# A change to a kernel

A Trainium2 kernel in raw Bass. Each change is traced through the code before it is run; then its result is given, and at the end why.

## The inputs

From the reference program:

~~~python
kernel_name = 'mk_vit_tower_d2_tok_img768_r4_24424e'
~~~

The reference program's inputs, by name, type and shape:

~~~text
x: float32 [64, 3, 64, 64]
L0_tok_ln_gamma: float32 [3840]
L0_tok_ln_beta: float32 [3840]
L0_tok_w: float32 [3840, 192]
L0_tok_b: float32 [192]
L0_attn_w_qkv: float32 [192, 576]
L0_attn_b_qkv: float32 [576]
L0_attn_scale: float32 [12]
L0_attn_w_proj: float32 [192, 192]
L0_attn_b_proj: float32 [192]
L0_ffn_gumbel_weights: float32 [3]
L0_ffn_n1l_g: float32 [192]
L0_ffn_n1l_b: float32 [192]
L0_ffn_n1s_g: float32 [192]
L0_ffn_n1s_b: float32 [192]
L0_ffn_w_qkv: float32 [192, 576]
L0_ffn_w_proj: float32 [192, 192]
L0_ffn_b_proj: float32 [192]
L0_ffn_n2l_g: float32 [192]
L0_ffn_n2l_b: float32 [192]
L0_ffn_n2s_g: float32 [192]
L0_ffn_n2s_b: float32 [192]
L0_ffn_w_fc1: float32 [192, 768]
L0_ffn_b_fc1: float32 [768]
L0_ffn_w_fc2: float32 [768, 192]
L0_ffn_b_fc2: float32 [192]
L1_attn_W_attn: float32 [576, 192]
L1_attn_W_out: float32 [192, 192]
L1_attn_lambda_q1: float32 [8]
L1_attn_lambda_k1: float32 [8]
L1_attn_lambda_q2: float32 [8]
L1_attn_lambda_k2: float32 [8]
L1_ffn_Wg: float32 [192, 4]
L1_ffn_bg: float32 [4]
L1_ffn_We: float32 [4, 192, 8]
L1_ffn_be: float32 [4, 8]
L1_ffn_W1: float32 [4, 8, 192, 768]
L1_ffn_b1: float32 [4, 8, 768]
L1_ffn_W2: float32 [4, 8, 768, 192]
L1_ffn_b2: float32 [4, 8, 192]
~~~

## The kernel

This version passes the check below. Parts that the changes do not touch are left out, as marked.

~~~python
from contextlib import ExitStack
import numpy as np
import concourse.bass as bass
from concourse import mybir
from concourse.alu_op_type import AluOpType as ALU
ACT = mybir.ActivationFunctionType
F32 = mybir.dt.float32
U32 = mybir.dt.uint32
I32 = mybir.dt.int32
F16 = mybir.dt.float16
AX_X = mybir.AxisListType.X
P = 128
B, NCH, IMG, PATCH = 64, 3, 64, 16
SIDE = IMG // PATCH
NTOK = SIDE * SIDE
TOK = B * NTOK
T = TOK // P
TB = P // NTOK
D = 192
HC = D // 2
H, HH, HD = 12, 6, 16
# ... lines 22 to 24 left out
HALF = TOK // 2
# ... lines 26 to 28 left out
NSH = 5
NF = NCH * ((PATCH + 2) ** 2 - 4)
FC, FP = 8, P
# ... lines 32 to 34 left out
G, E, KG, KE = 4, 8, 2, 4
NE = G * E
EPS_LN, EPS_GATE = 1e-5, 1e-6
LAMBDA_INIT = 0.8 - 0.6 * float(np.exp(-0.3 * 12))
KSEL = KG * KE
# ... lines 40 to 42 left out
STAGE = 2
REST = D - P
W1N = HID + MC // 2 * P
# ... lines 46 to 51 stand in the diff
        ("tok", "T", 0), ("ln", "A", 0), ("put", "A", 0), ("tok", "T", 1), ("ln", "A", 1), ("xT", "A", 0), ("put", "A", 1), ("qk", "A", (0, 0)),
        ("qk", "A", (0, 1)), ("xT", "A", 1), ("front", "A", (0, 0)), ("front", "A", (0, 1)), ("back", "A", (0, 0)), ("qk", "A", (1, 0)),
        ("back", "A", (0, 1)), ("bias", "A", 0), ("V", "A", 0), ("av", "A", (0, 0)), ("V", "A", 1), ("gumbel", "B", 0), ("av", "A", (0, 1)),
# ... lines 55 to 69 left out
        ("ln", "D", 1), ("probs", "D", 3), ("put", "D", 1), ("heads_add", "D", 1), ("heads_add", "D", 2), ("xT", "D", 1), ("heads_in", "D", 4),
        ("scores", "D", 4), ("heads_out", "D", 3), ("probs", "D", 4), ("heads_add", "D", 3), ("ln", "R", 0), ("heads_in", "D", 5), ("scores", "D", 5),
# ... lines 72 to 79 stand in the diff
             if not (i in (-1, PATCH) and j in (-1, PATCH))]
    moves = [(0, 0), (0, -1), (0, 1), (-1, 0), (1, 0)]
    rows = np.full((NSH, FC * FP), -1, np.int64)
# ... lines 83 to 90 left out
def repeat(ap, axis, n):
    ap = ap.unsqueeze(axis)
    shape = list(ap.shape)
    shape[axis] = n
    return ap.broadcast_to(shape)
def vit_tower(nc, a, out):
    ctx = ExitStack()
    with ctx:
        def sb(name, shape, dtype=F32):
            return ctx.enter_context(nc.sbuf_tensor(name, shape, dtype))
        normed_rows = nc.dram_tensor("normed_rows", (TOK + P, ROWN), F32, kind="Internal").ap()
        sems = {}
        def sem(name):
            if name not in sems:
                sems[name] = ctx.enter_context(nc.semaphore(name))
            return sems[name]
        ident = sb("ident", [P, P])
# ... lines 108 to 111 left out
        tri = sb("tri", [P, E * E])
# ... lines 113 to 130 left out
        weights["D"] = sb("wqkvD", [HC, 2, 3 * D])
        wout = {L: sb(f"wout{L}", [HC, 2, D]) for L in "ABS"}
        wout["D"] = sb("woutD", [P, 2, D])
# ... lines 134 to 144 left out
        picks_rows = sb("picks_rows", [P, T, KSEL], F16)
        iota_wide = sb("iota_wide", [P, P, KSEL], F16)
        iota = sb("iota", [P, P])
        less_tok = sb("less_tok", [P, T])
# ... lines 149 to 154 stand in the diff
        number_u = sb("number_u", [P, 2], U32)
        fetch_u = sb("fetch_u", [P, 2], U32)
        wr = sb("wr", [HC, 2, G + NE])
        route = sb("route", [P, G + NE])
        b2all = sb("b2all", [NE, D])
# ... lines 160 to 163 left out
        tile_hot = zx[:].bitcast(F16).rearrange("p (s a) -> p s a", a=MAXT)
        v_space = sb("v_space", [P, T * D + FC])
        V = v_space[:, 0:T * D].rearrange("p (t d) -> p t d", t=T)
        xT = sb("xT", [HC, 2, TOK])
# ... lines 168 to 172 left out
        numbers = sb("numbers", [P, T + 1])
# ... lines 174 to 182 left out
        def view(parts, n):
            v = arena[0:parts, at[0]:at[0] + n]
            at[0] += n
            return v
# ... lines 187 to 195 left out
        prodV = [view(P, H * H * HD) for _ in range(2)]
# ... lines 197 to 210 left out
        ptbd = [view(P, H * P).rearrange("p (h b i) -> p h b i", h=H, b=TB) for _ in range(3)]
        behind_attention = at[0]
# ... lines 213 to 219 stand in the diff
        sel = view(P, T * NE).rearrange("p (t e) -> p t e", t=T)
        earlier = view(P, (T + 1) * NE).rearrange("p (t e) -> p t e", t=T + 1)
        key = view(P, T * NE).rearrange("p (t e) -> p t e", t=T)
        shift = view(P, NE)
        padding = view(P, MAXT)
# ... lines 225 to 228 left out
        cT = view(NE, T * P).rearrange("p (t x) -> p t x", t=T)
        y = view(P, T * D).rearrange("p (t d) -> p t d", t=T)
        xrow = view(P, T * ROWN).rearrange("p (t n) -> p t n", t=T)
# ... lines 232 to 246 left out
        for which, r_, n_ in (("G", 4, G), ("E", 4 * G, E)):
# ... lines 248 to 251 left out
        def gview(which, part):
            return gparts[which, part]
# ... lines 254 to 258 left out
        def use(b, *key):
            uses[key] = (b, used[b])
            used[b] += 1
        def claim(*key):
            b, k = uses[key]
            if k:
                nc.tensor.wait_ge(free[b], k)
            return bank[b]
        def filled(eng, *key):
            b, k = uses[key]
            eng.wait_ge(full[b], k + 1)
            return bank[b]
        def was_read(eng, *key):
            b, k = uses[key]
            eng.wait_ge(free[b], k + 1)
        def full_of(*key):
            return full[uses[key][0]]
        def free_of(*key):
            return free[uses[key][0]]
        ORDER = tower_order()
        def plan(step, L, n):
# ... lines 280 to 307 left out
            elif step == "fc1":
                half, part, i = n
# ... lines 310 to 316 left out
            elif step == "heads_out":
                use(7, L, "oT", n)
                use(3, L, "proj", n)
            elif step == "norm":
# ... lines 321 to 332 stand in the diff
                    use(1 + q // 2 % 2, "y0", q)
        for entry in ORDER:
            plan(*entry)
        use(3, "landed")
        moe_base = list(used)
        lots = {}
        def load(eng, lot, dst, src):
            lots[lot] = lots.get(lot, 0) + 16
            eng.dma_start(dst, src).then_inc(sem(f"in_{lot}"), 16)
# ... lines 342 to 350 left out
        def expert_start(eng, e, least):
            return eng.value_load(starts[0:1, bass.ds(e, 1)], min_val=least, max_val=MAXT)
        block = ctx.enter_context(nc.Block())
        @block.sync
        def _(sp):
            load(sp, "fold", fold[:], a["fold"])
            for c in range(FC):
                sp.dma_start(w5[:, c], a["w5"][c]).then_inc(sem(f"in_filters{c}"), 16)
                sp.dma_start(xf[:, c], a["xf"][c]).then_inc(sem(f"in_pixels{c}"), 16)
# ... lines 360 to 388 left out
            sp.wait_ge(sem("pad_ready"), 1)
            sp.dma_start(out[TOK:TOK + P, :], padrow[:, 0:D]).then_inc(sem("padding_begun"), 16)
            sp.dma_start(normed_rows[TOK:TOK + P, :], padrow).then_inc(sem("rows_stored"), 16)
            for g, (t0, t1) in enumerate(GROUPS):
# ... lines 393 to 399 stand in the diff
        COL = {"bqkA": 0, "n1l": 4, "n1s": 8, "n2l": 12, "n2s": 16, "scaleA": 20, "bvA": 22}
        @block.gpsimd
        def _(pool):
            step = [0]
            def link(ins):
                step[0] += 1
                ins.then_inc(sem("pool_step"), 1)
                pool.wait_ge(sem("pool_step"), step[0])
# ... lines 408 to 410 left out
            tt = nc.gpsimd.tensor_tensor
            def fold_sums():
                loaded(pool, "fold")
                nc.gpsimd.tensor_copy(cnt_wide[:], repeat(cnt, 2, SQ)).then_inc(sem("cnt_widened"), 1)
# ... lines 415 to 425 left out
            def gumbel():
# ... lines 427 to 440 left out
                for i in range(3):
                    nc.gpsimd.tensor_scalar(out=w2s[i][:], in0=w2[:, :, 0:KEEP[i]], scalar1=gum[:, i:i + 1], scalar2=None, op0=ALU.mult).then_inc(sem("small_weights"), 1)
# ... lines 443 to 454 left out
            def add_bias(L, n):
# ... lines 456 to 461 left out
                for t in range(4 * n, 4 * n + 4):
                    pool.wait_ge(sem(f"normed_{L}"), t + 1)
                    nc.gpsimd.tensor_tensor(out=res[:, t, :], in0=res[:, t, :], in1=by[:], op=ALU.add).then_inc(sem(f"biased_{L}"), 1)
            def weigh(t):
                pool.wait_ge(sem("D_probs"), t + 1)
                was_read(pool, "D", "V", t)
                if t >= 2:
# ... lines 469 to 477 stand in the diff
                if step_name == "tok":
                    tok_rstd(n)
                    if n == 1:
                        clear_values()
                        loaded(pool, "late")
# ... lines 483 to 488 stand in the diff
                    add_bias(L, n)
                elif step_name == "gumbel":
# ... lines 491 to 504 stand in the diff
                    pool.wait_ge(sem("accumulated0"), 16)
# ... lines 506 to 512 stand in the diff
            for n in range(4):
                if n:
# ... lines 515 to 517 left out
                pool.indirect_dma_start(out=mo_stage[:, n % STAGE * ROWN:(n % STAGE + 1) * ROWN], out_offset=None, in_=normed_rows,
                                        in_offset=bass.IndirectOffsetOnAxis(ap=table_u[:, n:n + 1], axis=0)).then_inc(sem("rows_in"), 16)
            pool.wait_ge(sem("sums_begun"), 16 * T)
            pool.wait_ge(sem("landing_known"), 1)
            with pool.Fori(0, pairs) as pair:
                for s in range(2):
# ... lines 524 to 528 left out
                    pool.sem_inc(sem("result_free"), 1)
                    pool.wait_ge(sem("fetch_set"), fetch_set)
                    pool.sem_inc(sem("fetching"), 1)
                    pool.wait_ge(sem("rows_in"), fetched)
                    pool.sem_inc(sem("fetching"), 1)
# ... lines 534 to 536 left out
                    pool.sem_inc(sem("adding"), 1)
                    pool.wait_ge(sem(f"accumulated{1 - s}"), settled)
                    pool.sem_inc(sem("adding"), 1)
                    pool.indirect_dma_start(out=out, out_offset=bass.IndirectOffsetOnAxis(ap=number_u[:, s:s + 1], axis=0),
                                            in_=mo_res[:, s * D:(s + 1) * D], in_offset=None, compute_op=ALU.add).then_inc(sem(f"accumulated{s}"), 16)
            for s in range(2):
                pool.wait_ge(sem(f"accumulated{s}"), pool.snap(pairs * 16 + 16))
                pool.sem_inc(sem("adding"), 1)
            pool.wait_ge(sem("rows_in"), pool.snap(pairs * 32 + 64))
            pool.sem_inc(sem("fetching"), 1)
        @block.scalar
        def _(act):
# ... lines 549 to 554 left out
            def transposed(L, n):
                for k in range(2):
                    ps = filled(act, L, "xT", n, k)
                    dst = xT[:, k, n * HALF:(n + 1) * HALF]
# ... lines 559 to 563 left out
                    ins.then_inc(free_of(L, "xT", n, k), 1)
            def transposed_rows(t0, t1):
                for t in range(t0, t1):
                    ps = filled(act, "R", "xT", t)
                    nc.scalar.activation(xT[:, :, t * P:(t + 1) * P], ps[0:HC, 0:2 * P].rearrange("p (k x) -> p k x", k=2), ACT.Copy).then_inc(free_of("R", "xT", t), 1)
            def gate_exps(g):
                act.wait_ge(sem("gate_shifted"), 2 * g + 1)
                nc.scalar.activation(gview("E", "d"), gview("E", "d"), ACT.Exp).then_inc(sem("gate_exp"), 1)
                act.wait_ge(sem("gate_shifted"), 2 * g + 2)
                nc.scalar.activation(gview("G", "d"), gview("G", "d"), ACT.Exp).then_inc(sem("gate_exp"), 1)
            def number_rows(t0, t1):
                for t in range(t0, t1):
                    act.wait_ge(sem("row_hot"), t + 1)
                    hot = row_hot[:, t, :, :].rearrange("p x k -> p (x k)")
                    nc.scalar.activation(hot, hot, ACT.Copy, scale=less_tok[:, t:t + 1]).then_inc(sem("row_numbers"), 1)
# ... lines 579 to 600 left out
            def exps(L, n, f):
# ... lines 602 to 606 left out
                nc.scalar.activation(p, p, ACT.Exp, scale={"A": 1.0, "B": HD ** -0.5}[L]).then_inc(sem(f"{L}_exp"), 1)
            def attend(L, n, s):
                _, q, _ = attended(n, s)
                if q is not None:
                    ps = filled(act, L, "oT", q)
                    k = turn[L, q]
                    if k >= 2:
                        act.wait_ge(full_of(*by_turn[k - 2][:1], "proj", by_turn[k - 2][1]), uses[by_turn[k - 2][0], "proj", by_turn[k - 2][1]][1] + 1)
                    nc.scalar.activation(oT[:, k % 2, :, :].rearrange("p k x -> p (k x)"), ps[0:HC, 0:2 * P], ACT.Copy).then_inc(free_of(L, "oT", q), 1)
# ... lines 616 to 619 left out
            def hidden(n, part, i):
                for m in range(3 * part, 3 * part + 3):
                    ps = filled(act, "fc1", i, m)
                    nc.scalar.activation(hT[i][:, m, :], ps[:, :], ACT.Gelu, bias=b1_sb[:, m:m + 1]).then_inc(free_of("fc1", i, m), 1)
            def store_qv(t):
# ... lines 625 to 627 left out
                nc.scalar.activation(V[:, t, :], ps[:, 0:D], ACT.Copy).then_inc(free_of("D", "V", t), 1)
            def head_exps(t):
                act.wait_ge(sem("D_shifted"), t + 1)
                nc.scalar.activation(scD[t % 3], scD[t % 3], ACT.Exp, scale=(HD // 2) ** -0.5).then_inc(sem("D_exp"), 1)
            def store_heads(q):
                ps = filled(act, "D", "oT", q)
                if q >= 2:
                    act.wait_ge(full_of("D", "proj", q - 2), uses["D", "proj", q - 2][1] + 1)
                nc.scalar.activation(oT_heads[:, q % 2, :, :].rearrange("p k x -> p (k x)"), ps[:, 0:2 * P], ACT.Copy).then_inc(free_of("D", "oT", q), 1)
            loaded(act, "small")
            act.wait_ge(sem("ones_set"), 2)
            for step_name, L, n in ORDER:
# ... lines 640 to 661 left out
                    store_heads(n)
                elif step_name == "norm":
# ... lines 664 to 671 stand in the diff
                    sums_begin(*GROUPS[n])
            def expert(e, first, end):
                u = e % AHEAD
                if e and e + AHEAD - 1 < NE:
                    act.wait_ge(full[0], first + moe_base[0])
                    load_expert(act, (u + AHEAD - 1) % AHEAD, e + AHEAD - 1)
                b1 = mo_w2[u][:, MC * D:W2N]
                act.wait_ge(sem(f"in_expert{u}"), 32 * (e // AHEAD + 1))
                with act.Fori(first, end) as i:
                    act.wait_ge(full[0], i + moe_base[0])
                    for m in range(MC):
                        act.wait_ge(full[2 + m], i + (moe_base[2 + m] + 1))
                        nc.scalar.activation(mo_hT[:, m, :], bank[2 + m][:, 0:P], ACT.Gelu, bias=b1[:, m:m + 1]).then_inc(free[2 + m], 1)
            act.wait_ge(sem("table_ready"), 1)
            first, end = expert_start(act, 0, 0), expert_start(act, 1, 1)
            for e in range(NE):
                after = expert_start(act, e + 2, 1) if e + 2 <= NE else None
                expert(e, first, end)
                first, end = end, after
        @block.vector
        def _(dve):
            step = [0]
            def link(ins):
                step[0] += 1
                ins.then_inc(sem("dve_step"), 1)
                dve.wait_ge(sem("dve_step"), step[0])
            tt, ts, stt = nc.vector.tensor_tensor, nc.vector.tensor_scalar, nc.vector.scalar_tensor_tensor
            loaded(dve, "fold")
            nc.vector.tensor_copy(weff[:, :, D:D + 1], cnt.unsqueeze(2)).then_inc(sem("means_column"), 1)
            for c in range(FC):
                dve.wait_ge(sem(f"in_filters{c}"), 16)
                ins = ts(out=weff[:, c, 0:D], in0=w5[:, c, 0, :], scalar1=gamma5[:, 0, c:c + 1], scalar2=None, op0=ALU.mult)
                for v in range(NSH):
# ... lines 705 to 714 left out
                    if v < NSH - 1:
                        dve.wait_ge(sem("dve_step"), step[0])
# ... lines 717 to 761 left out
            STREAMS = {"A": (h, xn), "z": (h, z), "B": (z, xn), "M": (z, xn), "D": (h, xn)}
            def layernorm(L, n):
                src, dst = STREAMS[L]
                dve.wait_ge(sem("ln_rstd"), ln[L, n])
                for t in range(4 * n, 4 * n + 4):
                    ts(out=dst[:, t, :], in0=src[:, t, :], scalar1=mv[:, t, 0:1], scalar2=rstd[:, t:t + 1],
                       op0=ALU.subtract, op1=ALU.mult).then_inc(sem(f"normed_{L}"), 1)
# ... lines 769 to 774 left out
            def softmax_front(L, n, f):
# ... lines 776 to 778 left out
                if L == "A":
                    stt(out=p, in0=sc, scalar=cols_sb[:, COL["scaleA"] + f:COL["scaleA"] + f + 1], in1=repeat(selfmask[:], 1, IB), op0=ALU.mult, op1=ALU.add).then_inc(free_of(L, "score", n, f), 1)
# ... lines 781 to 783 left out
                tt(out=p, in0=sc, in1=repeat(smx[:, f, :], 2, NTOK), op=ALU.subtract).then_inc(sem("A_shifted") if L == "A" else free_of(L, "score", n, f), 1)
            def softmax_back(L, n, f):
# ... lines 786 to 789 left out
                tt(out=p, in0=p, in1=repeat(srec[:, f, :], 2, NTOK), op=ALU.mult).then_inc(sem(f"{L}_probs"), 1)
            def attend(L, n, s):
                res = {"A": h, "B": z}[L]
                t, _, p = attended(n, s)
                if t is not None:
                    ps = filled(dve, L, "PT", t)
                    k = turn[L, t]
                    if k >= 3:
                        dve.wait_ge(full_of(*by_turn[k - 3][:1], "oT", by_turn[k - 3][1]), uses[by_turn[k - 3][0], "oT", by_turn[k - 3][1]][1] + 1)
                    src = ps[:, 0:D].rearrange("p (h i) -> p h i", i=NTOK)
                    tt(out=ptbd[k % 3], in0=repeat(src, 2, TB),
                       in1=repeat(repeat(blockmask[:], 1, H), 3, NTOK), op=ALU.mult).then_inc(free_of(L, "PT", t), 1)
                if p is not None:
                    dve.wait_ge(sem(f"biased_{L}"), p + 1)
                    ps = filled(dve, L, "proj", p)
                    tt(out=res[:, p, :], in0=ps[:, 0:D], in1=res[:, p, :], op=ALU.add).then_inc(free_of(L, "proj", p), 1)
            def add_ffn(t):
                dve.wait_ge(sem("biased_M"), t + 1)
                ps = filled(dve, "fc2", t)
                tt(out=z[:, t, :], in0=ps[:, 0:D], in1=z[:, t, :], op=ALU.add).then_inc(free_of("fc2", t), 1)
                was_read(dve, "fc2", t)
                link(tt(out=h[:, t, :], in0=z[:, t, :], in1=h[:, t, :], op=ALU.add))
            def find_lambda():
# ... lines 813 to 820 left out
                link(tt(out=lam[:, 4:5], in0=lam[:, 3:4], in1=lam[:, 2:3], op=ALU.subtract))
                link(ts(out=lam[:, 5:6], in0=lam[:, 4:5], scalar1=LAMBDA_INIT, scalar2=None, op0=ALU.subtract))
                link(ts(out=lam[:, 7:8], in0=lam[:, 5:6], scalar1=1.0 - LAMBDA_INIT, scalar2=None, op0=ALU.mult))
                link(nc.vector.memset(headfac[:], 1.0))
# ... lines 825 to 838 stand in the diff
                chosen, d, mx = gview(which, "sel"), gview(which, "d"), gview(which, "mx")
                dve.wait_ge(sem("gate_exp"), order)
                link(tt(out=d, in0=d, in1=chosen, op=ALU.mult))
# ... lines 842 to 845 left out
            def normalize_rows(n):
                dve.wait_ge(sem("ln_rstd"), ln["R", n])
                for t in range(*GROUPS[n]):
                    ts(out=xrow[:, t, 0:D], in0=h[:, t, :], scalar1=mv[:, t, 0:1], scalar2=rstd[:, t:t + 1],
                       op0=ALU.subtract, op1=ALU.mult).then_inc(sem("normed_R"), 1)
            def gates(g, t0, t1):
# ... lines 852 to 857 stand in the diff
                tt(out=lgG[:, 0:R, :], in0=lg[:, :, 0:G], in1=repeat(route[:, 0:G], 1, R), op=ALU.add)
                tt(out=lgE.rearrange("p (r g) e -> p r (g e)", r=R), in0=lg[:, :, G:G + NE], in1=repeat(route[:, G:G + NE], 1, R), op=ALU.add).then_inc(free_of("logit", g), 1)
                was_read(dve, "logit", g)
                choose_top("E", lgE, R * G, E, KE)
                choose_top("G", lgG, R, G, KG)
# ... lines 863 to 872 stand in the diff
                        link(ins)
                ins.then_inc(sem("chosen"), 1)
            def slots(g, t0, t1):
                R = t1 - t0
                ps = filled(dve, "place", g)
                place = ps[:, 0:R * NE].rearrange("p (t e) -> p t e", t=R)
                mine = key[:, t0:t1, :]
                tt(out=mine, in0=place, in1=repeat(slot1[:], 1, R), op=ALU.add).then_inc(free_of("place", g), 1)
                was_read(dve, "place", g)
                link(tt(out=mine, in0=mine, in1=sel[:, t0:t1, :], op=ALU.mult))
                choose(t0, t1)
                link(ts(out=slots_u[:, t0:t1, :], in0=slots_u[:, t0:t1, :], scalar1=P - 1, scalar2=None, op0=ALU.bitwise_and))
# ... lines 885 to 894 stand in the diff
                for t in range(t0, t1):
                    ins = nc.vector.max(out=top8[:, t, :], in_=key[:, t, :])
                link(ins)
                link(ts(out=slots_u[:, t0:t1, :], in0=top8[:, t0:t1, :], scalar1=1.0, scalar2=None, op0=ALU.subtract))
            def build_table():
# ... lines 900 to 903 left out
                link(tt(out=key, in0=key, in1=earlier[:, 0:T, :], op=ALU.add))
                rows_hot(*GROUPS[1])
                dve.wait_ge(sem("row_hot"), T)
                choose(0, T)
# ... lines 908 to 922 stand in the diff
                was_read(dve, "counts")
                link(tt(out=tilecmp, in0=repeat(tiles_f[:, 0, :], 2, T - 1), in1=repeat(steps[:], 1, NE), op=ALU.is_gt))
                link(nc.vector.reduce_sum(tiles_f[:, 1, :], tilecmp, AX_X))
                link(ts(out=tiles_f[:, 1, :], in0=tiles_f[:, 1, :], scalar1=1.0, scalar2=None, op0=ALU.add))
# ... lines 927 to 933 left out
                nc.vector.memset(starts[:, 0:1], 0).then_inc(sem("table_ready"), 1)
            def head_scores(t):
# ... lines 936 to 940 left out
                tt(out=pr, in0=repeat(k, 1, H), in1=repeat(q, 2, H), op=ALU.mult).then_inc(free_of("D", "qk", t), 1)
# ... lines 942 to 946 left out
                tt(out=sc3, in0=sc3, in1=repeat(mx, 2, H), op=ALU.subtract).then_inc(sem("D_shifted"), 1)
            def head_probs(q):
# ... lines 949 to 951 left out
                link(nc.vector.reduce_sum(mx, sc3, AX_X))
                link(nc.vector.reciprocal(mx, mx))
# ... lines 954 to 960 stand in the diff
                tt(out=h[:, q, :], in0=ps[:, 0:D], in1=h[:, q, :], op=ALU.add).then_inc(free_of("D", "proj", q), 1)
            for step_name, L, n in ORDER:
# ... lines 963 to 971 left out
                elif step_name == "bias":
                    loaded(dve, "small")
                    ps = filled(dve, "bias")
                    tt(out=bias["A"][:], in0=ps[:, 0:D], in1=bias["A"][:], op=ALU.add).then_inc(free_of("bias"), 1)
                    was_read(dve, "bias")
                    dve.sem_inc(sem("bias_made"), 1)
# ... lines 978 to 993 left out
                elif step_name == "norm":
                    normalize_rows(n)
                elif step_name == "gates":
# ... lines 997 to 1002 stand in the diff
                    build_table()
            ps = filled(dve, "landed")
            nc.vector.tensor_copy(landed[:], ps[0:1, 0:P]).then_inc(free_of("landed"), 1)
# ... lines 1006 to 1011 left out
            dve.sem_inc(sem("landing_known"), 1)
# ... lines 1013 to 1017 left out
                nc.vector.tensor_copy(mo_x[:, 0:D], mo_stage[:, bass.ds(i % STAGE * ROWN, D)]).then_inc(sem("rows_staged"), 1)
            def take_columns(i):
                dve.wait_ge(full[1], i + (moe_base[1] + 1))
# ... lines 1021 to 1026 stand in the diff
                first = dve.value_load(starts[0:1, bass.ds(e, 1)], min_val=0, max_val=MAXT - 1)
                end = dve.value_load(starts[0:1, bass.ds(e + 1, 1)], min_val=1, max_val=MAXT)
                with dve.Fori(first, end) as i:
# ... lines 1030 to 1035 left out
                    nc.vector.tensor_copy(fetch_u[:, bass.ds(half, 1)], table_u[:, bass.ds(ahead, 1)]).then_inc(sem("fetch_set"), 1)
                    dve.wait_ge(full[0], summing)
                    ts(out=mo_new[:, bass.ds(new, D)], in0=bank[0][:, 0:D], scalar1=mo_gates[:, bass.ds(gate, 1)], scalar2=None, op0=ALU.mult).then_inc(free[0], 1)
                    dve.sem_inc(sem("scaling"), 1)
                    dve.wait_ge(sem("result_free"), added)
                    dve.sem_inc(sem("scaling"), 1)
# ... lines 1042 to 1045 left out
        def _(pe):
            mm = nc.tensor.matmul
            pe.wait_ge(sem("ones_set"), 2)
            def tokenize():
# ... lines 1050 to 1060 left out
                def square_columns(t0, t1):
                    for t in range(t0, t1):
                        q, at = t // 2 * SQ, t % 2 * P
                        mm(bank[t][:, D + 1:D + 2], square_rows[q:q + 1, at:at + P], ones[q:q + 1, 0:1], start=False, stop=True, skip_group_check=True).then_inc(full_of("tok", t), 1)
# ... lines 1065 to 1123 left out
            def attend(L, n, s):
# ... lines 1125 to 1131 left out
                if q is not None:
# ... lines 1133 to 1139 left out
                    ins.then_inc(full_of(L, "oT", q), 1)
                if p is not None:
# ... lines 1142 to 1148 left out
                    ins.then_inc(full_of(L, "proj", p), 1)
            def make_bias():
# ... lines 1151 to 1155 left out
                ins.then_inc(full_of("bias"), 1)
            def hidden(n, part, i):
# ... lines 1158 to 1162 left out
                for m in range(3 * part, 3 * part + 3):
# ... lines 1164 to 1166 left out
                    ins.then_inc(full_of("fc1", i, m), 1)
            def ffn_out(t):
# ... lines 1169 to 1181 left out
                ins.then_inc(full_of("fc2", t), 1)
            def heads_in(t):
# ... lines 1184 to 1187 left out
                for name, c0, c1 in (("qk", 0, 2 * D), ("V", 2 * D, 3 * D)):
                    ps = claim("D", name, t)
                    for k in range(2):
# ... lines 1191 to 1197 stand in the diff
                for b in range(H):
                    r = b % 2 * REST
                    ins = mm(ps[r:r + REST, P:2 * P], prodV[q % 2][:, b * D + P:(b + 1) * D], ident[:], start=(b < 2), stop=(b >= H - 2))
                ins.then_inc(full_of("D", "oT", q), 1)
                was_read(pe, "D", "oT", q)
                ps = claim("D", "proj", q)
                for k in range(2):
# ... lines 1205 to 1221 stand in the diff
                    loaded(pe, "late")
                pe.wait_ge(sem("chosen"), g + 1)
                ps = claim("place", g)
                mm(ps[:, 0:(t1 - t0) * NE], ones[:], earlier[:, t0:t1, :], start=True, stop=False)
                mm(ps[:, 0:(t1 - t0) * NE], prefix[:], sel[:, t0:t1, :], start=False, stop=True).then_inc(full_of("place", g), 1)
            def sums_begin(t0, t1):
                pe.wait_ge(sem("chosen"), GROUPS.index((t0, t1)) + 1)
                ps = claim("cT", t0)
                for t in range(t0, t1):
                    ins = nc.tensor.transpose(ps[0:NE, (t - t0) * P:(t - t0 + 1) * P], xrow[:, t, D:ROWN], ident[:])
                ins.then_inc(full_of("cT", t0), 1)
                was_read(pe, "cT", t0)
# ... lines 1234 to 1241 stand in the diff
                elif step_name == "xT":
                    transposes(L, n)
# ... lines 1244 to 1258 left out
                    heads_in(n)
                elif step_name == "heads_out":
# ... lines 1261 to 1280 stand in the diff
            pe.wait_ge(sem("first_tiles"), 1)
            mm(ps[0:1, 0:P], first_f[:, NE:NE + 1], ident[:], start=True, stop=True).then_inc(full_of("landed"), 1)
            def transpose_rows(i):
                pe.wait_ge(sem("rows_staged"), i + 1)
# ... lines 1285 to 1291 stand in the diff
                u = e % AHEAD
                w1e = mo_w1[u]
                w2e = mo_w2[u][:, 0:MC * D].rearrange("p (m d) -> p m d", m=MC)
                pe.wait_ge(sem(f"in_expert{u}"), 32 * (e // AHEAD + 1))
                with pe.Fori(first, end) as i:
                    pe.wait_ge(free[1], i + (moe_base[1] + 1))
                    for m in range(MC):
                        mm(bank[2 + m][:, 0:P], w1e[:, m * P:(m + 1) * P], mo_xT[:, 0, :], start=True, stop=False)
                    for m in range(MC):
                        r, c = m % 2 * REST, HID + m // 2 * P
                        mm(bank[2 + m][:, 0:P], w1e[r:r + REST, c:c + P], mo_xT[r:r + REST, 1, :], start=False, stop=True).then_inc(full[2 + m], 1)
                    transpose_rows(i + 1)
                    pe.wait_ge(free[0], i + moe_base[0])
                    for m in range(MC):
                        pe.wait_ge(free[2 + m], i + (moe_base[2 + m] + 1))
                        ins = mm(bank[0][:, 0:D], mo_hT[:, m, :], w2e[:, m, :], start=(m == 0), stop=(m == MC - 1))
# ... lines 1308 to 1317 stand in the diff
    import concourse.bacc as bacc
    from concourse.bass_utils import run_bass_kernel_spmd
    f32 = np.float32
    i = {k: np.asarray(v) for k, v in inputs.items()}
    order, rows = pixel_layout()
# ... lines 1323 to 1356 left out
    arr["iota"] = np.tile(np.arange(P, dtype=f32)[None], (P, 1))
# ... lines 1358 to 1360 left out
    arr["tri"] = np.tile(np.where(np.arange(E)[None, :] < np.arange(E)[:, None], 0.0, np.finfo(f32).tiny).astype(f32).reshape(1, E * E), (P, 1))
# ... lines 1362 to 1380 left out
~~~

## The check

Each version is built for the chip and then run in the instruction-level simulator with its race detector on. The run must end, and the outputs must be finite and agree with the reference within bounds. A version can fail by a data race, a semaphore race, a deadlock, NaN or inf, wrong values, a read of memory that it has not written, or a refusal by the build. The simulator fills memory that was never written with NaN and refuses most reads of bytes that still belong to an earlier tile. The race detector takes semaphore waits and drains, with what follows from them, as order. Queue order serves between TensorE's matmuls and transposes, except in the row-tile case below; on another engine it does not order a compute instruction's write after an earlier compute instruction's read, whatever the distance. It also counts as data races, when nothing orders them, two engines on one PSUM bank and 32-partition quadrant, reads included; two matmuls from different row tiles of one tiling mode into one bank and quadrant; and two Pool instructions in which different Q7 cores both read or both write the same 16 partitions, the cores being counted from each operand's start partition. A wait on an engine's compute instruction covers its earlier compute instructions. Most reads of SBUF or PSUM bytes last written under another tensor's name are refused, padding included.

## Change 1, to the kernel above

~~~diff
--- before.py
+++ after.py
@@ -46,6 +46,10 @@
 ROWN = D + NE
 MAXT = KSEL * T + NE
 GROUPS = ((0, 4), (4, 8))
+WEIGH = 4
+FIRST = 16
+CELL = E * E + E
+PACK, PACKED = 3, (NE + 1) // 3
 NEG = -1.0e30
 def tower_order():
     return [
@@ -72,8 +76,8 @@
         ("heads_in", "D", 6), ("heads_in", "D", 7), ("heads_out", "D", 4), ("norm", "R", 0), ("scores", "D", 6), ("probs", "D", 5),
         ("scores", "D", 7), ("heads_out", "D", 5), ("probs", "D", 6), ("heads_add", "D", 4), ("heads_out", "D", 6), ("probs", "D", 7),
         ("heads_add", "D", 5), ("gates", "R", 0), ("heads_out", "D", 7), ("heads_add", "D", 6), ("heads_add", "D", 7), ("ln", "R", 1),
-        ("begin", "R", 0), ("norm", "R", 1), ("gates", "R", 1), ("slots", "R", 0), ("slots", "R", 1), ("counts", "R", 0), ("begin", "R", 1),
-        ("table", "R", 0),
+        ("places", "R", 0), ("slots", "R", 0), ("norm", "R", 1), ("hot", "R", (0, 2)), ("gates", "R", 1), ("rows", "R", (0, 2)), ("begin", "R", 0),
+        ("places", "R", 1), ("hot", "R", (2, 4)), ("rows", "R", (2, 4)), ("slots", "R", 1), ("counts", "R", 0), ("begin", "R", 1), ("table", "R", 0),
     ]
 def pixel_layout():
     order = [(c, i, j) for c in range(NCH) for i in range(-1, PATCH + 1) for j in range(-1, PATCH + 1)
@@ -149,6 +153,7 @@
         row_hot = sb("row_hot", [P, T, P, KSEL], F16)
         table_u = sb("table_u", [P, MAXT + 8], U32)
         starts = sb("starts", [P, NE + 2], I32)
+        packed = sb("packed", [1, 2, PACKED], I32)
         landed = sb("landed", [1, P], I32)
         first_f = sb("first_f", [P, NE + 1])
         parity = sb("parity", [1, P], I32)
@@ -213,7 +218,7 @@
         at[0] = behind_heads
         hT = [view(P, MC * HALF).rearrange("p (m t) -> p m t", m=MC) for _ in range(3)] + [hT_large]
         at[0] = behind_heads
-        cmpa = view(P, 4 * NE * E)
+        cmpa = view(P, 4 * G * CELL + 4 * G * G)
         gwork = view(P, 2 * 4 * (G + NE) + 4 * (1 + G))
         lgG = view(P, 4 * G).rearrange("p (r e) -> p r e", e=G)
         lgE = view(P, 4 * NE).rearrange("p (r e) -> p r e", e=E)
@@ -321,12 +326,13 @@
                 for q in range(*GROUPS[n]):
                     use(q % 2, "R", "xT", q)
                 use(2, "logit", n)
-            elif step == "slots":
-                use(2, "place", n)
+            elif step == "places":
+                use(4, "place", n)
             elif step == "counts":
-                use(2, "counts")
+                use(4, "counts")
             elif step == "table":
-                use(0, "table")
+                use(0, "table", 0)
+                use(5, "table", 1)
             elif step == "begin":
                 use(0, "cT", GROUPS[n][0])
                 for q in range(*GROUPS[n], 2):
@@ -393,7 +399,7 @@
                 sp.wait_ge(sem("chosen"), g + 1)
                 sp.dma_start(normed_rows[t0 * P:t1 * P, :].rearrange("(t p) n -> p t n", p=P), xrow[:, t0:t1, :]).then_inc(sem("rows_stored"), 16)
                 for t in range(t0, t1):
-                    sp.wait_ge(sem("sums_added"), t // 2 + 1)
+                    was_read(sp, "y0", t - t % 2)
                     sp.dma_start(out[t * P:(t + 1) * P, :], y[:, t, :]).then_inc(sem("sums_begun"), 16)
             sp.wait_ge(sem("padding_begun"), 16)
             sp.wait_ge(sem("sums_begun"), 16 * T)
@@ -469,9 +475,13 @@
                     pool.wait_ge(full_of("D", "oT", t - 2), uses["D", "oT", t - 2][1] + 1)
                 p = peff[t % 2].rearrange("p (a b) -> p b a", a=H)
                 v = V[:, t, :].rearrange("p (b x) -> p b x", x=HD)
-                nc.gpsimd.tensor_tensor(out=prodV[t % 2].rearrange("p (b a x) -> p b a x", a=H, x=HD), in0=repeat(p, 3, HD), in1=repeat(v, 2, H), op=ALU.mult).then_inc(sem("D_weighed"), 1)
+                o = prodV[t % 2].rearrange("p (b a x) -> p b a x", a=H, x=HD)
+                for b in range(0, H, H // WEIGH):
+                    s = slice(b, b + H // WEIGH)
+                    nc.gpsimd.tensor_tensor(out=o[:, s], in0=repeat(p[:, s], 3, HD), in1=repeat(v[:, s], 2, H), op=ALU.mult).then_inc(sem("D_weighed"), 1)
             def zero_rows():
                 was_read(pool, "fc2", T - 1)
+                nc.gpsimd.memset(cmpa[:, 0:4 * G * CELL], 0.0).then_inc(sem("compare_clear"), 1)
                 nc.gpsimd.memset(padrow, 0.0).then_inc(sem("pad_ready"), 1)
             fold_sums()
             for step_name, L, n in ORDER:
@@ -483,6 +493,8 @@
                         nc.gpsimd.tensor_copy(iota_wide[:], repeat(iota[:], 2, KSEL)).then_inc(sem("iota_widened"), 1)
                 elif step_name == "ln":
                     ln_rstd(L, n)
+                    if L == "R" and n == 0:
+                        zero_rows()
                 elif step_name == "put" and L in "BM":
                     add_bias(L, n)
                 elif step_name == "V" and L == "A":
@@ -491,14 +503,14 @@
                     gumbel()
                 elif step_name == "probs":
                     weigh(n)
-                elif step_name == "slots" and n == 0:
-                    zero_rows()
-                elif step_name == "begin":
-                    for t in range(*GROUPS[n], 2):
-                        was_read(pool, "y0", t)
-                        nc.gpsimd.tensor_tensor(out=y[:, t:t + 2, :], in0=y[:, t:t + 2, :], in1=h[:, t:t + 2, :], op=ALU.add).then_inc(sem("sums_added"), 1)
             loaded(pool, "late")
             link(nc.gpsimd.tensor_copy(number_u[:, 0:1], numbers[:, T:T + 1]))
+            pool.wait_ge(sem("table_ready"), 1)
+            by_place = starts[0:1, 0:NE + 1].rearrange("p (j k) -> p k j", k=PACK)
+            link(nc.gpsimd.tensor_scalar(out=packed[:, 0, :], in0=by_place[:, 1, :], scalar1=float(P), scalar2=None, op0=ALU.mult))
+            link(nc.gpsimd.tensor_tensor(out=packed[:, 0, :], in0=packed[:, 0, :], in1=by_place[:, 0, :], op=ALU.add))
+            link(nc.gpsimd.tensor_scalar(out=packed[:, 1, :], in0=by_place[:, 2, :], scalar1=float(P * P), scalar2=None, op0=ALU.mult))
+            nc.gpsimd.tensor_tensor(out=packed[:, 1, :], in0=packed[:, 1, :], in1=packed[:, 0, :], op=ALU.add).then_inc(sem("starts_packed"), 1)
             pool.wait_ge(sem("padding_begun"), 16)
             for s in range(2):
                 if s:
@@ -506,7 +518,6 @@
                 pool.indirect_dma_start(out=out, out_offset=bass.IndirectOffsetOnAxis(ap=number_u[:, 0:1], axis=0),
                                         in_=padrow[:, 0:D], in_offset=None, compute_op=ALU.add).then_inc(sem(f"accumulated{s}"), 16)
             pool.wait_ge(sem("accumulated1"), 16)
-            pool.wait_ge(sem("table_ready"), 1)
             pairs = pool.value_load(starts[0:1, NE + 1:NE + 2], min_val=1, max_val=MAXT // 2)
             pool.wait_ge(sem("table_built"), 1)
             pool.wait_ge(sem("rows_stored"), 16 * (len(GROUPS) + 1))
@@ -664,8 +675,8 @@
                     transposed_rows(*GROUPS[n])
                 elif step_name == "gates":
                     gate_exps(n)
-                elif step_name == "slots" and n == 0:
-                    number_rows(*GROUPS[0])
+                elif step_name == "rows":
+                    number_rows(*n)
                 elif step_name == "table":
                     number_rows(*GROUPS[1])
                 elif step_name == "begin":
@@ -825,14 +836,28 @@
                 link(ts(out=headfac[:, 1, :], in0=headfac[:, 1, :], scalar1=lam[:, 7:8], scalar2=None, op0=ALU.mult))
                 link(ts(out=headfac[:, 0, :], in0=headfac[:, 0, :], scalar1=1.0 - LAMBDA_INIT, scalar2=None, op0=ALU.mult))
             def choose_top(which, lg, R, n, k):
-                a4 = cmpa[:, 0:R * n * n].rearrange("p (r a b) -> p r a b", a=n, b=n)
-                other, own = repeat(lg, 2, n), repeat(lg, 3, n)
                 chosen, d, mx = gview(which, "sel"), gview(which, "d"), gview(which, "mx")
                 link(nc.vector.reduce_max(mx, lg, AX_X))
                 tt(out=d, in0=lg, in1=repeat(mx, 2, n), op=ALU.subtract).then_inc(sem("gate_shifted"), 1)
-                link(tt(out=a4, in0=other, in1=own, op=ALU.subtract))
-                least = tri[:].rearrange("p (a b) -> p a b", b=E)[:, 0:n, 0:n]
-                link(tt(out=a4, in0=a4, in1=repeat(least, 1, R), op=ALU.is_ge))
+                if which == "E":
+                    cells = cmpa[:, 0:R * CELL]
+                    flat = lg.rearrange("p r e -> p (r e)")
+                    for w in (n // 2, n // 4, n // 8):
+                        pairs = flat.rearrange("p (q s w) -> p q s w", s=2, w=w)
+                        low, high = pairs[:, :, 0, :], pairs[:, :, 1, :]
+                        block = cells.rearrange("p (q x) -> p q x", x=2 * w * (n + 1))
+                        below = block[:, :, w * n:2 * w * n].rearrange("p q (a b) -> p q a b", b=n)[:, :, :, 0:w]
+                        above = block[:, :, 0:w * n].rearrange("p q (a b) -> p q a b", b=n)[:, :, :, w:2 * w]
+                        tt(out=below, in0=repeat(low, 2, w), in1=repeat(high, 3, w), op=ALU.is_ge)
+                        ins = tt(out=above, in0=repeat(high, 2, w), in1=repeat(low, 3, w), op=ALU.is_gt)
+                    link(ins)
+                    a4 = cells.rearrange("p (r x) -> p r x", x=CELL)[:, :, 0:n * n].rearrange("p r (a b) -> p r a b", b=n)
+                else:
+                    a4 = cmpa[:, 4 * G * CELL:4 * G * CELL + R * n * n].rearrange("p (r a b) -> p r a b", a=n, b=n)
+                    other, own = repeat(lg, 2, n), repeat(lg, 3, n)
+                    link(tt(out=a4, in0=other, in1=own, op=ALU.subtract))
+                    least = tri[:].rearrange("p (a b) -> p a b", b=E)[:, 0:n, 0:n]
+                    link(tt(out=a4, in0=a4, in1=repeat(least, 1, R), op=ALU.is_ge))
                 link(nc.vector.reduce_sum(chosen, a4, AX_X))
                 link(ts(out=chosen, in0=chosen, scalar1=float(k), scalar2=None, op0=ALU.is_lt))
             def top_gates(which, R, n, order):
@@ -852,6 +877,7 @@
                 R = t1 - t0
                 if g == 0:
                     loaded(dve, "late")
+                    dve.wait_ge(sem("compare_clear"), 1)
                     link(nc.vector.memset(earlier[:, 0, :], 0.0))
                 ps = filled(dve, "logit", g)
                 lg = ps[:, 0:R * (G + NE)].rearrange("p (r e) -> p r e", r=R)
@@ -863,10 +889,9 @@
                 top_gates("E", R * G, E, 2 * g + 1)
                 top_gates("G", R, G, 2 * g + 2)
                 for name, dst in (("sel", sel[:, t0:t1, :]), ("d", xrow[:, t0:t1, D:ROWN])):
-                    for q in range(R):
-                        ins = tt(out=dst[:, q, :].rearrange("p (g e) -> p g e", g=G), in0=gview("E", name)[:, q * G:(q + 1) * G, :],
-                                 in1=repeat(gview("G", name)[:, q, :], 2, E), op=ALU.mult)
-                    link(ins)
+                    ins = tt(out=dst.rearrange("p r (g e) -> p r g e", g=G), in0=gview("E", name).rearrange("p (r g) e -> p r g e", r=R),
+                             in1=repeat(gview("G", name), 3, E), op=ALU.mult)
+                link(ins)
                 for t in range(t0, t1):
                     ins = tt(out=earlier[:, t + 1, :], in0=earlier[:, t, :], in1=sel[:, t, :], op=ALU.add)
                     if t < t1 - 1:
@@ -885,10 +910,8 @@
                 if g == 0:
                     link(ts(out=less_tok[:], in0=numbers[:, 0:T], scalar1=float(TOK), scalar2=None, op0=ALU.subtract))
                 link(nc.vector.tensor_copy(picks_rows[:, t0:t1, :], slots_u[:, t0:t1, :]))
-                if g == 0:
-                    dve.wait_ge(sem("iota_widened"), 1)
-                    rows_hot(t0, t1)
             def rows_hot(t0, t1):
+                dve.wait_ge(sem("iota_widened"), 1)
                 for t in range(t0, t1):
                     tt(out=row_hot[:, t, :, :], in0=iota_wide[:], in1=repeat(picks_rows[:, t, :], 1, P), op=ALU.is_equal).then_inc(sem("row_hot"), 1)
             def choose(t0, t1):
@@ -908,15 +931,19 @@
                 link(ts(out=slots_u[:], in0=slots_u[:], scalar1=7, scalar2=None, op0=ALU.logical_shift_right))
                 link(nc.vector.tensor_copy(picks[:], slots_u[:]))
                 tiles = picks[:].rearrange("p t k -> p (t k)")
+                tt(out=tile_hot[:, :, 0:FIRST], in0=repeat(iota[:, 0:FIRST], 1, T * KSEL), in1=repeat(tiles, 2, FIRST), op=ALU.is_equal).then_inc(sem("tile_hot"), 1)
                 for c in range(4):
                     s = slice(c * 2 * KSEL, (c + 1) * 2 * KSEL)
-                    tt(out=tile_hot[:, s, :], in0=repeat(iota[:, 0:MAXT], 1, 2 * KSEL), in1=repeat(tiles[:, s], 2, MAXT), op=ALU.is_equal).then_inc(sem("tile_hot"), 1)
+                    tt(out=tile_hot[:, s, FIRST:MAXT], in0=repeat(iota[:, FIRST:MAXT], 1, 2 * KSEL), in1=repeat(tiles[:, s], 2, MAXT - FIRST), op=ALU.is_equal).then_inc(sem("tile_hot"), 1)
+                    if c == 2:
+                        number_tokens(0, 0, FIRST)
+                        dve.sem_inc(sem("table_built"), 1)
                 nc.vector.tensor_copy(table_u[:, MAXT:MAXT + 8], numbers[:, T:T + 1].broadcast_to([P, 8]))
-                ps = filled(dve, "table")
-                link(ts(out=padding, in0=ps[:, 0:MAXT], scalar1=0.0, scalar2=numbers[:, 0:1], op0=ALU.is_equal, op1=ALU.mult))
-                stt(out=table_u[:, 0:MAXT], in0=ps[:, 0:MAXT], scalar=float(TOK), in1=padding, op0=ALU.add, op1=ALU.add).then_inc(free_of("table"), 1)
-                was_read(dve, "table")
-                dve.sem_inc(sem("table_built"), 1)
+            def number_tokens(part, c0, c1):
+                ps = filled(dve, "table", part)
+                link(ts(out=padding[:, c0:c1], in0=ps[:, 0:c1 - c0], scalar1=0.0, scalar2=numbers[:, 0:1], op0=ALU.is_equal, op1=ALU.mult))
+                stt(out=table_u[:, c0:c1], in0=ps[:, 0:c1 - c0], scalar=float(TOK), in1=padding[:, c0:c1], op0=ALU.add, op1=ALU.add).then_inc(free_of("table", part), 1)
+                was_read(dve, "table", part)
             def count_tiles():
                 ps = filled(dve, "counts")
                 nc.vector.tensor_copy(tiles_f[:, 0, :], ps[:, 0:NE]).then_inc(free_of("counts"), 1)
@@ -954,7 +981,7 @@
                 link(tt(out=mx, in0=mx, in1=headfac[:].rearrange("p s h -> p (s h)"), op=ALU.mult))
                 link(tt(out=sc3, in0=sc3, in1=repeat(mx, 2, H), op=ALU.mult))
                 if q >= 2:
-                    dve.wait_ge(sem("D_weighed"), q - 1)
+                    dve.wait_ge(sem("D_weighed"), WEIGH * (q - 1))
                 tt(out=peff[q % 2], in0=sc[:, 0:H * H], in1=sc[:, H * H:2 * H * H], op=ALU.add).then_inc(sem("D_probs"), 1)
             def add_heads(q):
                 ps = filled(dve, "D", "proj", q)
@@ -997,6 +1024,8 @@
                     gates(n, *GROUPS[n])
                 elif step_name == "slots":
                     slots(n, *GROUPS[n])
+                elif step_name == "hot":
+                    rows_hot(*n)
                 elif step_name == "counts":
                     count_tiles()
                 elif step_name == "table":
@@ -1021,6 +1050,7 @@
                 nc.vector.tensor_copy(mo_xT.rearrange("p k t -> p (k t)"), bank[1][:, 0:2 * P]).then_inc(free[1], 1)
             dve.wait_ge(sem("table_ready"), 1)
             stage_rows(0)
+            number_tokens(1, FIRST, MAXT)
             take_columns(0)
             stage_rows(1)
             with dve.Fori(0, NE) as e:
@@ -1191,7 +1221,7 @@
                         ins = mm(ps[:, 0:c1 - c0], xT[:, k, t * P:(t + 1) * P], W[:, k, c0:c1], start=(k == 0), stop=(k == 1))
                     ins.then_inc(full_of("D", name, t), 1)
             def heads_out(q):
-                pe.wait_ge(sem("D_weighed"), q + 1)
+                pe.wait_ge(sem("D_weighed"), WEIGH * (q + 1))
                 ps = claim("D", "oT", q)
                 for b in range(H):
                     mm(ps[:, 0:P], prodV[q % 2][:, b * D:b * D + P], ident[:], start=(b == 0), stop=(b == H - 1))
@@ -1205,17 +1235,19 @@
                     ins = mm(ps[:, 0:D], oT_heads[:, q % 2, k, :], wout["D"][:, k, :], start=(k == 0), stop=(k == 1))
                 ins.then_inc(full_of("D", "proj", q), 1)
             def logits(g, t0, t1):
-                for t in range(t0, t1):
-                    pe.wait_ge(sem("normed_R"), t + 1)
-                    ps = claim("R", "xT", t)
-                    for k in range(2):
-                        ins = nc.tensor.transpose(ps[0:HC, k * P:(k + 1) * P], xrow[:, t, k * HC:(k + 1) * HC], ident[:])
-                    ins.then_inc(full_of("R", "xT", t), 1)
-                ps = claim("logit", g)
-                for t in range(t0, t1):
-                    was_read(pe, "R", "xT", t)
-                    for k in range(2):
-                        ins = mm(ps[:, (t - t0) * (G + NE):(t - t0 + 1) * (G + NE)], xT[:, k, t * P:(t + 1) * P], wr[:, k, :], start=(k == 0), stop=(k == 1))
+                logit = claim("logit", g)
+                for t in range(t0, t1 + 1):
+                    if t < t1:
+                        pe.wait_ge(sem("normed_R"), t + 1)
+                        ps = claim("R", "xT", t)
+                        for k in range(2):
+                            ins = nc.tensor.transpose(ps[0:HC, k * P:(k + 1) * P], xrow[:, t, k * HC:(k + 1) * HC], ident[:])
+                        ins.then_inc(full_of("R", "xT", t), 1)
+                    if t > t0:
+                        q = t - 1
+                        was_read(pe, "R", "xT", q)
+                        for k in range(2):
+                            ins = mm(logit[:, (q - t0) * (G + NE):(q - t0 + 1) * (G + NE)], xT[:, k, q * P:(q + 1) * P], wr[:, k, :], start=(k == 0), stop=(k == 1))
                 ins.then_inc(full_of("logit", g), 1)
             def places(g, t0, t1):
                 if g == 0:
@@ -1234,8 +1266,13 @@
                 for t in range(t0, t1, 2):
                     ps = claim("y0", t)
                     for q in range(2):
-                        ins = mm(ps[:, q * D:(q + 1) * D], cT[:, t + q, :], b2all[:], start=True, stop=True)
+                        was_read(pe, "D", "proj", t + q)
+                    mm(ps[:, 0:2 * D], ident[:], h[:, t:t + 2, :].rearrange("p t d -> p (t d)"), start=True, stop=False)
+                    for q in range(2):
+                        ins = mm(ps[:, q * D:(q + 1) * D], cT[:, t + q, :], b2all[:], start=False, stop=(q == 1))
                     ins.then_inc(full_of("y0", t), 1)
+            def three_starts(j):
+                return pe.value_load(packed[0:1, 1, j:j + 1], min_val=0, max_val=MAXT * (P * P + P + 1))
             for step_name, L, n in ORDER:
                 if step_name == "tok" and n == 0:
                     tokenize()
@@ -1261,20 +1298,25 @@
                     heads_out(n)
                 elif step_name == "norm":
                     logits(n, *GROUPS[n])
-                elif step_name == "slots":
+                elif step_name == "places":
                     places(n, *GROUPS[n])
                 elif step_name == "counts":
                     mm(claim("counts")[:, 0:NE], ones[:], earlier[:, T, :], start=True, stop=True).then_inc(full_of("counts"), 1)
                 elif step_name == "table":
-                    pe.wait_ge(sem("table_ready"), 1)
-                    tile_starts = [expert_start(pe, e, min(e, 1)) for e in range(18)]
-                    ps = claim("table")
+                    pe.wait_ge(sem("starts_packed"), 1)
+                    held = [three_starts(j) for j in range(8)]
+                    ps = claim("table", 0)
+                    pe.wait_ge(sem("row_numbers"), T)
+                    pe.wait_ge(sem("tile_hot"), 1)
+                    for q in range(T * KSEL):
+                        ins = mm(ps[:, 0:FIRST], row_hot[:, q // KSEL, :, q % KSEL], tile_hot[:, q, 0:FIRST], start=(q == 0), stop=(q == T * KSEL - 1))
+                    ins.then_inc(full_of("table", 0), 1)
+                    ps = claim("table", 1)
                     for c in range(4):
-                        pe.wait_ge(sem("row_numbers"), 2 * c + 2)
-                        pe.wait_ge(sem("tile_hot"), c + 1)
+                        pe.wait_ge(sem("tile_hot"), c + 2)
                         for q in range(c * 2 * KSEL, (c + 1) * 2 * KSEL):
-                            ins = mm(ps[:, 0:MAXT], row_hot[:, q // KSEL, :, q % KSEL], tile_hot[:, q, :], start=(q == 0), stop=(q == T * KSEL - 1))
-                    ins.then_inc(full_of("table"), 1)
+                            ins = mm(ps[:, 0:MAXT - FIRST], row_hot[:, q // KSEL, :, q % KSEL], tile_hot[:, q, FIRST:MAXT], start=(q == 0), stop=(q == T * KSEL - 1))
+                    ins.then_inc(full_of("table", 1), 1)
                 elif step_name == "begin":
                     sums_begin(*GROUPS[n])
             ps = claim("landed")
@@ -1285,7 +1327,10 @@
                 for k in range(2):
                     ins = nc.tensor.transpose(bank[1][:, k * P:(k + 1) * P], mo_x[:, k * P:(k + 1) * P], ident[:])
                 ins.then_inc(full[1], 1)
-            tile_starts += [expert_start(pe, e, 1) for e in range(18, 25)]
+            held += [three_starts(j) for j in range(8, PACKED)]
+            def tile_start(e):
+                v = held[e // PACK]
+                return pe.snap(v % P if e % PACK == 0 else v // P % P if e % PACK == 1 else v // (P * P))
             pe.wait_ge(free[1], moe_base[1])
             transpose_rows(0)
             def expert(e, first, end):
@@ -1308,10 +1353,11 @@
                     ins.then_inc(full[0], 1)
             for m in range(MC):
                 pe.wait_ge(free[2 + m], moe_base[2 + m])
+            first = tile_start(0)
             for e in range(NE):
-                if e + 2 >= 25 and e + 2 <= NE:
-                    tile_starts.append(expert_start(pe, e + 2, 1))
-                expert(e, tile_starts[e], tile_starts[e + 1])
+                end = tile_start(e + 1)
+                expert(e, first, end)
+                first = end
         for k, v in lots.items():
             assert v == LOT[k], (k, v)
 def kernel(**inputs):
~~~

### Trace

1. The hunks in order.
 - Constants: WEIGH=4, FIRST=16, CELL=72, PACK=3, PACKED=33//3=11.
 - ORDER tail: adds "places", "hot" and "rows", and moves "begin" 0.
 - New SBUF `packed` [1,2,11] I32.
 - `cmpa` grows from 4·32·8=1024 to 4·4·72+64=1216 floats.
 - plan: "place" and "counts" move to bank 4; "table" splits into bank 0 and bank 5.
 - sync: y is stored after `was_read(sp, "y0", ...)`.
 - pool: `weigh` in four pieces, cmpa memset, `zero_rows` moved, y+h add removed, starts packed.
 - scalar: `number_rows` keyed on "rows".
 - vector: pairwise E comparison, gates product in one op, `rows_hot` split, table in two parts.
 - PE: D_weighed scaled, logits pipelined, h added by identity matmul, starts unpacked from registers.

2. ORDER. Does each engine still do its share in a consistent order? The tail is gates0, ..., ln R1, places0, slots0, norm1, hot(0,2), gates1, rows(0,2), begin0, places1, hot(2,4), rows(2,4), slots1, counts, begin1, table. PE does places0 (needs chosen≥1 from gates0), norm1 (normed_R), begin0, places1, counts, begin1, table. DVE does slots0, norm1, hot(0,2), gates1, hot(2,4), slots1. PE norm1 waits only on DVE normalize_rows, which follows slots0, which waits for places0. ACT "norm" does transposed_rows and "gates" does gate_exps; rows(0,2) waits for row_hot≥2, made before gates1. No cycle appears. Then number_rows(4,8) at "table" needs row_hot from build_table; PE waits `row_numbers` ≥ 8 = 4+4. Counts agree.

3. Bank 4 for places: use order is place0, place1, counts, with claims in the same order. Bank 2 still serves logit0, then logit1. Begin uses bank 0 for cT and banks 1 or 2 for y0: `1 + q // 2 % 2` gives y0(0) bank 1, y0(2) bank 2, y0(4) bank 1, y0(6) bank 2. plan walks ORDER, so use numbers follow program order: norm1 takes R xT 4..7 on banks 0/1 and logit1 on bank 2 before begin0. PE claims in that order too. In `logits`, `claim("logit", g)` now precedes the transposes; logit1's claim waits for bank 2's earlier use, logit0, read in gates0. That is earlier DVE work, so it closes.

4. Does pipelining break accumulation? For t=t0..t1, transpose t goes to bank t%2, then matmuls for t-1 go to bank 2. `claim` for t waits for the previous reader of that bank (xT t-2, or earlier). ACT reads each in turn. `start=(k == 0)` on disjoint columns clears bits only after earlier groups finished; PE order keeps each pair adjacent to itself with transposes on another bank. Correct.

5. Moe counters. `moe_base = list(used)` now includes the changed counts; banks 0, 1 and 2+m are based on it. Bank 5 has the "table",1 use, claimed by PE in "table" and released by DVE in `number_tokens(1,...)`, placed after `stage_rows(0)` and before `take_columns(0)`. PE waits `free[2 + m] ≥ moe_base[2 + m]` before expert matmuls, so bank 5 (m=3) waits for that read. PE before it: `free[1] ≥ moe_base[1]`, transpose_rows(0), which waits rows_staged≥1 from stage_rows(0). DVE then runs number_tokens(1), needing full table 1, issued before. No deadlock. stage_rows(0) needs rows_in, from Pool gathers of `table_u[:, n]`, n=0..3, after `table_built`. Those columns lie in 0..15, written in part 0 at c==2. `was_read(dve,"table",0)` precedes `sem_inc(table_built)`. Good. PE's "landed" follows on bank 3; DVE's filled("landed") follows build_table.

6. Does the part 0 read deadlock? At c==2, DVE waits full table 0. PE's part 0 needs tile_hot≥1, row_numbers≥8 and starts_packed≥1. starts_packed needs table_ready, made by count_tiles or the middle of build_table; the line `nc.vector.memset(starts[:, 0:1], 0).then_inc(sem("table_ready"), 1)` is at the end of count_tiles, which runs before "table". Pool reaches the packing after its loop, waiting table_ready. ACT's number_rows(4,8) needs row_hot from `rows_hot(*GROUPS[1])`, before choose. PE "begin" 1 precedes table and waits on ACT only. Closed.

7. Tile columns. Can columns 4..15 be read while part 1 is being written? Part 1 writes 16..MAXT on DVE; loop copies `fetch_u ← table_u[ahead]` on DVE later, after `was_read`. `table_u[:, MAXT:]` copy predates. MAXT = 8·8+32=96. PSUM columns fit a bank. tile_hot count: 1 then 2..5; PE waits c+2. Part 0 writes a strided [.., 0:16] f16 slice and is matched by the matmul. `first_f`/landing lines are unaltered.

8. `number_tokens` is defined after the call site inside build_table, but as a closure in the same function called later; it resolves. `padding[:, c0:c1]` link order holds. `scalar2=numbers[:,0:1]` unchanged.

9. Pool packing. `starts[0:1, 0:33].rearrange("p (j k) -> p k j", k=3)` gives [1,3,11]; value j = s[3j]+128·s[3j+1]+16384·s[3j+2]. Max 96·16513=1,585,248 < 2^24, so fp32 is exact, and integer add is exact. int32 with float scalar multiply: exact products. Are all 33 entries written before? starts index NE=32 inclusive is read by the old expert_start for e up to NE, so yes. Does table_ready cover them? A wait on an engine's compute instruction covers its earlier compute instructions, and the old readers relied on the same semaphore. Pool instruction reads on partition 0 with link waits between. Last instruction incs starts_packed. The tensor_scalar at `packed[:,1]` is linked before the final add.

10. PE decode: `v % P`, `v // P % P`, `v // (P*P)`; with powers of two on nonnegative values. E.g. s=5,6,7: 5+768+114688=115461; %128=5; //128=902, %128=6; //16384=7. Correct. Old code gave min_val 1 for the ends; now bounds start at 0 for the expression. Fori(first,end) accepts runtime values; earlier min e≥1 was given for ends, possibly to satisfy a check or to know a nonempty loop. ACT gives 0 for the first and 1 for the rest; DVE gives 0 for every `first` and 1 for every `end`. Does Fori demand end>0 statically? The printed lines do not show. Register count: 11 held plus `first`, `end` against up to 25 earlier, smaller. `pe.snap` per expert takes a register each; 33 snaps could accumulate, as the prior version carried 33 tile_starts with late loads, suggesting release with liveness.

11. compare_clear. cmpa memset by Pool in `zero_rows` after ln R0, waiting `was_read(pool,"fc2",T-1)`. cmpa lies at behind_heads, aliasing hT of the FFN "B"/M stage. hT reads by PE for fc2 complete once fc2 7 is filled and read. But the name: arena is one tensor, views share it. Between fc2 and D, do others use this space? The names after behind_heads include hT and the gate views; D attention buffers sit before behind_heads. hT is used only in the FFN. padrow's memset was already in zero_rows under the same wait, and its position after `at[0] = behind_heads` is left out. Moving zero_rows earlier, at ln R0, which precedes later D heads: could padrow alias D buffers? xrow is written by norm R0 in the middle of D heads, so that zone is already free of D buffers then. But Pool weigh runs afterwards; only extra delay. gview "gwork" is separate.

12. Diagonal and gaps: E uses block strides. For w=4: pair block is 2·4·9=72 = CELL; below at offset 36..72 as (a 4, b 8) cols 0:4; row a at 36+8a, which should be row 4+a at 32+8a with column shift 4: address 36+8a+x = row 4+a, column 4+x. Above: offset 8a+4+x = row a, column 4+x. Both write columns 4..7?

13. Check the operands. Below, rows 4..7, should compare against columns 0..3, at 32+8a+x. The address 36+8a+x read with row pitch 8 is (4+a, 4+x), colliding with nothing in above but landing on the within-half cells. Yet block offset uses pitch x=2w(n+1): for w=2, block is 36, below offset 16·... block[18... no: w·n=16..32. So w·n for w=4 is 32, not 36. The slice is 32:64, thus address 32+8a+x = (4+a, x). Correct; step 12's offset 36 was an error. For w=2: pitch 36 = 4 rows plus 4 columns, the diagonal step; below 16+8a+x = (2+a, x), above (a, 2+x). Second block 36 = (4,4). w=1: pitch 18 = (2,2). Row r starts at 72r. All off-diagonal cells are covered; the diagonal stays 0 from the memset.

14. Sense. `a4[r,a,b]` sums over b to count rivals beating a. Old: (lg[b]-lg[a]) ≥ tri, with tri 0 for b<a, tiny for others. Below: a high, b low: low≥high, with `repeat(low, 2, w)` along a and `repeat(high, 3, w)` along b. Above: high > low, where b is high. Matches; diagonal 0. The rearrange grouping requires 288·4 = 1152 cells divisible: 72·16=1152. Rank: below is [P, q, w, w]; for w=1, q=64; four dims, with p plus three free, legal. a4 4-D in the old form too. The six ops write disjoint cells, and only the last is linked, which covers the earlier ones. Reading lgE: the previous `link(reduce_max)` covers its producing add. The next choose_top on gates1 overwrites cells after linked sums. The memset wait precedes the first use.

15. Gates product: out [P,R,4,8], in0 [P,4,4,8], in1 `repeat(gview("G"),3,8)`: gview G is [P,R,4] → [P,R,4,8]. The xrow slice has row stride ROWN, so p plus three dims. `link(ins)` now sits after the loop, linking only the second op; the sel op precedes it, covered by the completion. Next reads sel: fine.

16. Weigh pieces. WEIGH·(q-1) and WEIGH·(q+1) match. H//4=3; slices `p[:, s]` of [p b a] repeat to [P,3,12,16]. Disjoint writes. Each reads the same 16 partitions per core from partition 0, so no core mixing.

17. y: `ident @ h` start=True over 384 columns, then cT matmuls start=False stop on last. ident.T·h = h in fp32 passes, within bounds. `was_read(pe,"D","proj",t+q)` waits DVE's h write for D heads_add; h tile is finished there and normalization does not write h. y's copy from y0 is by ACT or DVE; `was_read(sp,"y0",...)` waits free of that copy, same semaphore Pool used. sync's wait is on free[b]≥k+1 for banks 1/2, incremented by ordered readers. sync order: begin0 y stores after chosen≥1 and rows. cT, K=32 rows, row tile 0 of a 32-row tile against the 128-row ident matmul in one bank: different tiling modes, and the passing code already writes K=1 `square_rows` matmuls into one bank with full-height matmuls in the tokenizer. The detector names different row tiles of one tiling mode, so it does not apply.

18. Removed Pool step: sums_added no longer gates; pool's h read gone. Does anything else wait sums_added? Left-out lines cannot show. `padding_begun` waits remain. Space: 192 floats plus 88 bytes, small; the arena total is not printed.

19. Forecast: every traced count, bank and address closes. The riskiest new access is the early cmpa/padrow memset, closed by `was_read(pool, "fc2", T - 1)` and `dve.wait_ge(sem("compare_clear"), 1)`; next is the register arithmetic on PE. A pass is expected.

Verdict before the run: it passes the check (chance of passing: 77 in 100).

### Result

The version passed the check. It also gave the right result on a Trainium2 chip.

## Why change 1 passed

A near version deadlocked:

~~~text
DeadlockException: Deadlock detected!
simulate(): machine quiescent with 11 timeline(s) still parked — deadlock:
  The program has branches, so an instruction said to be still to come may never run.
  Core 0: DVE is stuck at I-3300 (Memset, kernel.py:881): compare_clear (Sem210) is 0 and must be >= 1. Nothing found on this core adds to it.
  Core 0: PL is stuck at I-363 (TensorScalarPtr, kernel.py:454): ln_stats (Sem157) is 11 and must be >= 12. DVE I-3379 (BNStatsAggregate, kernel.py:770) would add 1, but comes 49 instructions after I-3300, where DVE is stuck.
[cut]
~~~

From that version to this one:

~~~diff
--- before.py
+++ after.py
@@ -494,4 +494,6 @@
                 elif step_name == "ln":
                     ln_rstd(L, n)
+                    if L == "R" and n == 0:
+                        zero_rows()
                 elif step_name == "put" and L in "BM":
                     add_bias(L, n)
@@ -502,6 +504,4 @@
                 elif step_name == "probs":
                     weigh(n)
-                    if L == "R" and n == 0:
-                        zero_rows()
             loaded(pool, "late")
             link(nc.gpsimd.tensor_copy(number_u[:, 0:1], numbers[:, T:T + 1]))
~~~

The change could most easily have broken at the new `dve.wait_ge(sem("compare_clear"), 1)` in `gates`. Only `zero_rows` satisfies it, through `nc.gpsimd.memset(cmpa[:, 0:4 * G * CELL], 0.0).then_inc(sem("compare_clear"), 1)`, so `zero_rows` must be called on Pool's walk of `ORDER`. The passing version calls it in the "ln" branch under `if L == "R" and n == 0`, and `("ln", "R", 0)` is in `ORDER`, before `("gates", "R", 0)`. Its own wait, `was_read(pool, "fc2", T - 1)`, is met by DVE's `add_ffn`, which comes well before.

The near version put the same test under `step_name == "probs"`. The printed "probs" entries carry L "D", so the test never holds and the memset is never issued. The message agrees: DVE is stuck at the Memset I-3300 with compare_clear at 0, and "Nothing found on this core adds to it". Pool's stop at ln_stats, 11 of 12, follows, since the missing increment stands behind I-3300. The rule comes from the code and the message: a wait needs an increment that is actually emitted.

The values hold too: the six comparisons write every off-diagonal cell, equality favours the lower index as `tri` did, and the diagonal keeps the cleared 0.

The trace in hindsight. The forecast was right. Steps 11 and 14 decided it, with step 19 naming the clear and its wait.

False steps:
- Step 2, "waits only on DVE normalize_rows": `logits` also has `was_read(pe, "R", "xT", q)`, met by ACT, and bank claims.
- Step 6, "waits on ACT only": `sums_begin` also waits `chosen` and `was_read(pe, "D", "proj", t + q)`, both raised by DVE.
- Step 12, "below at offset 36..72": for w=4 the slice is 32:64, as step 13 corrects.

Step 10 guessed at register release and `Fori` bounds; step 11 rested on left-out buffer positions, step 17 on the left-out y copy, step 18 on unseen `sums_added` waits. The pass settles these doubts for this version, and the chip's right result supports it.

To carry over. When a change adds a semaphore wait whose only increment sits in a helper called from a branch of a schedule walk, check that the schedule contains an entry meeting every condition of that branch, and that it comes early enough for the waiting engine.
